# A change to a kernel

A Trainium2 kernel in raw Bass. Each change is traced through the code before it is run; then its result is given, and at the end why.

## The inputs

The reference program's inputs, by name, type and shape:

~~~text
x: float32 [12500, 16]
src: int32 [412500]
dst: int32 [412500]
edge_attr_16: float32 [412500, 16]
edge_type_8: int32 [412500]
edge_type_90: int32 [412500]
L0_gnn_Ws: float32 [16, 16]
L0_gnn_Wa: float32 [1, 48]
L0_gnn_weight: float32 [30, 16, 16]
L0_gnn_w_comp: float32 [90, 30]
L1_gnn_edge_emb: float32 [8, 256]
L1_gnn_w_ih: float32 [48, 16]
L1_gnn_w_hh: float32 [48, 16]
L1_gnn_b_ih: float32 [48]
L1_gnn_b_hh: float32 [48]
~~~

## The kernel

This version passes the check below. Parts that the changes do not touch are left out, as marked.

~~~python
import concourse.bass as bass
from concourse import mybir
from contextlib import ExitStack
F32 = mybir.dt.float32
F32R = mybir.dt.float32r
I32 = mybir.dt.int32
BF16 = mybir.dt.bfloat16
F16 = mybir.dt.float16
ALU = mybir.AluOpType
ACT = mybir.ActivationFunctionType
AX = mybir.AxisListType.X
P = 128
D = 16
EPS = 1e-5
CHUNK = 62
# ... lines 16 to 21 stand in the diff
        self.groups = GROUPS_OF[n]
        self.quads = len(self.groups)
        self.first = [sum(self.groups[:q]) for q in range(self.quads)]
        self.strips, self.mats, self.rows = strips, mats, rows
        self.share = sum(self.groups)
        self.own = CHUNK - self.share
        assert min(self.groups) > DUO and max(self.groups) == QUAD
# ... lines 29 to 34 stand in the diff
        return m * self.duos + (q * (QUAD // DUO) + duo + 1)
    def duo_columns(self, q, duo):
        return range(duo * DUO, min(duo * DUO + DUO, self.groups[q]))
# ... lines 38 to 44 stand in the diff
    CHUNKS = -(-EDGES // (P * CHUNK))
    CHUNKS += CHUNKS % 2
    COLS = CHUNKS * CHUNK
# ... lines 48 to 50 left out
    TILES = -(-NODES // P)
# ... lines 52 to 55 left out
    RD = D + 1
# ... lines 57 to 61 left out
    PICKS = TILES // 2
    assert TILES % 4 == 2 and 2 * RW <= 2 * CHUNK * 2 * D
# ... lines 64 to 69 stand in the diff
    BLOCKS = 5
    BLOCK_TILES = -(-TILES // BLOCKS)
    BLOCK_W = BLOCK_TILES * D
    PADDED = BLOCKS * BLOCK_TILES
    STACKS = 4
    STACK_TILES = PADDED // STACKS
    FIFTH, FIFTH_BITS = 205, 10
# ... lines 77 to 83 stand in the diff
    OWN_RUNS = TILES - STATE_RUNS - CAT_RUNS - SUM0_RUNS - 2 * SUM1_RUNS
    STRIP = 32
    assert TYPES <= STRIP
    LEFT_PARTS = (0, 0, 0, 1, 1, 1, 2, 2)
# ... lines 88 to 90 left out
    with ctx:
        def sb(name, shape, dt=F32):
            return ctx.enter_context(nc.sbuf_tensor(name, shape, dt))
        def ps(name, shape, dt=F32):
            return ctx.enter_context(nc.psum_tensor(name, shape, dt))
        def sem(name):
            return ctx.enter_context(nc.semaphore(name))
        def sems(name):
            return [sem(f"{name}_{h}") for h in range(2)]
        relation_dram = nc.dram_tensor("relation_mats", (D * RELS, D), F32).ap()
        table0 = nc.dram_tensor("relation_table", (TILES * P * RELS, RD), F32).ap()
# ... lines 102 to 107 stand in the diff
        x_tile = sb("x_tile", [P, 2, len(LEFT_PARTS), D], BF16)
        state = sb("state", [P, PADDED, D])
        cat = sb("cat", [P, 2, GROUP, 2 * D])
        src_sb = sb("src_sb", [P, COLS + 2 * CHUNK], I32)
        types_sb = sb("types_sb", [P, COLS + 2 * CHUNK], I32)
# ... lines 113 to 115 left out
        whole = sb("whole", [P, COLS])
        ident = sb("ident", [P, P])
# ... lines 118 to 124 left out
        mats = sb("mats", [RELS, D * D])
# ... lines 126 to 129 left out
        he_w = sb("he_w", [P, D])
        rel_rows = sb("rel_rows", [RELS, D, D])
# ... lines 132 to 144 stand in the diff
        parts_size = 3 * PADDED * D // 2
        work = sb("work", [P, max(work_at[-1], parts_size)])
# ... lines 147 to 166 left out
        he = sb("he", [P, 2, CHUNK, D])
        rows0 = sb("rows0", [P, 2, CHUNK, RD])
        rel_w = rows0[0:D, :, :, :].rearrange("p h c f -> p (h c f)")[:, 0:RW].rearrange("p (r f) -> p r f", f=RD)
        rows1 = rows0[:, :, :, 0:D]
        he_dot = sb("he_dot", [P, CHUNK, D])
        weighted = he_dot
        scanned = sb("scanned", [P, 2, CHUNK, 2 * D])
        scanned1 = scanned[:, :, :, :].rearrange("p h c f -> p h (c f)")[:, :, 0:CHUNK * D].rearrange(
# ... lines 175 to 180 stand in the diff
        bounds = sb("bounds", [P, 2])
# ... lines 182 to 201 left out
        first = sb("first", [P, 4])
# ... lines 203 to 228 left out
        ps_misc = ps("ps_misc", [P, 512])
# ... lines 230 to 250 left out
        he_in, he_used, he_tail = sems("he_in"), sems("he_used"), sem("he_tail")
        chunk_step = sem("chunk_step")
        scan0_set, scan0_out = sems("scan0_set"), sems("scan0_out")
        node_step = sem("node_step")
        dst_rows_out, holder_set, picked_ps = sem("dst_rows_out"), sem("holder_set"), sem("picked_ps")
        pick_step, run_row_set = sem("pick_step"), sem("run_row_set")
        runs_in, runs_step = sem("runs_in"), sem("runs_step")
        carry_step = sem("carry_step")
        ends_ps, carry_ps, carry_set, fixed = sem("ends_ps"), sem("carry_ps"), sem("carry_set"), sem("fixed")
        gather_begun = sem("gather_begun")
        group0_set, sums0_in, sums0_used = sems("group0_set"), sems("sums0_in"), sem("sums0_used")
        ln_step = sem("ln_step")
        var_set, std_set, y_set = sem("var_set"), sem("std_set"), sem("y_set")
        state_set = sem("state_set")
        yT_ps, yT_sb, t1_ps, t1_sb, t1_out = sem("yT_ps"), sem("yT_sb"), sem("t1_ps"), sem("t1_sb"), sems("t1_out")
        idx1_set, rows1_in, cont_set = sems("idx1_set"), sems("rows1_in"), sem("cont_set")
        scan1_set, scan1_out = sems("scan1_set"), sems("scan1_out")
        group1_set, sums1_in = sems("group1_set"), sems("sums1_in")
        m_set, mT_ps, mT_sb = sem("m_set"), sem("mT_ps"), sem("mT_sb")
        gates_ps, gates_set, pre_set, cand_set = sem("gates_ps"), sem("gates_set"), sem("pre_set"), sem("cand_set")
# ... lines 271 to 277 stand in the diff
        picked_set = sems("picked_set")
        products_ps, products_used, rows_made = sems("products_ps"), sems("products_used"), sems("rows_made")
        edge_in, edge_step, spread_set = sem("edge_in"), sem("edge_step"), sem("spread_set")
        summed, sums_sb, sums_out = sem("summed"), sem("sums_sb"), sem("sums_out")
        out_set, out_out = sems("out_set"), sems("out_out")
        block = ctx.enter_context(nc.Block())
        def wait_past(eng, signal, value):
            if not (isinstance(value, int) and value <= 0):
                eng.wait_ge(signal, value)
        def col(n):
            return bass.ds(n * CHUNK, CHUNK)
# ... lines 289 to 296 left out
        he_full = bass.AP(tensor=edge_attr.tensor, offset=edge_attr.offset,
# ... lines 298 to 301 left out
        table1_v = table1.rearrange("(t p r) f -> p t (r f)", p=P, r=TYPES)
        out_v = out[0:(TILES - 1) * P, :].rearrange("(t p) f -> p t f", p=P)
# ... lines 304 to 314 stand in the diff
            (runs_view(state[:, :, :].rearrange("p t f -> p (t f)"), STATE_RUNS), OWN_RUNS),
# ... lines 316 to 323 left out
        def out_of_order(eng):
            eng.wait_ge(order_flag, 1)
            return eng.If(eng.value_load(disorder[0:1, 0:1], min_val=0, max_val=1))
        WEIGHTS_IN, X_IN, EDGES_IN, LATE_IN, HE_IN = 4 * 16, 2 * 16, 12 * 16, 13 * 16, 16
        SUMS_IN = 16 * GROUP
        layers = [
            Layer(0, types_sb, RELS, RELS,
# ... lines 331 to 336 stand in the diff
                sp.dma_start(wcT[:, :], w_comp.rearrange("r b -> b r")).then_inc(weights_in, 16)
# ... lines 338 to 345 left out
                sp.dma_start(x_sb[0:TAIL, TILES - 1, :], x[(TILES - 1) * P:NODES, :]).then_inc(x_in, 16)
                sp.wait_ge(mats_sb, 1)
                sp.dma_start(relation_dram.rearrange("(i r) o -> r i o", r=RELS),
                             mats[:, :].rearrange("r (i o) -> r i o", o=D)).then_inc(mats_out, 16)
                sp.wait_ge(mats_out, 16)
                sp.dma_start(rel_w[:, :, 0:D], relation_dram.rearrange("(r i) o -> i r o", i=D)).then_inc(rel_in, 16)
                sp.dma_start(rel_rows[:, :, :], relation_dram.rearrange("(r i) o -> r i o", i=D)).then_inc(rel_in, 16)
# ... lines 353 to 358 stand in the diff
            def store_tile(t, k):
                sp.wait_ge(t0_sb, t + 1)
                sp.dma_start(table0_v[:, bass.ds(t, 1), :], t0_tiles[k].unsqueeze(1)).then_inc(t0_out[k], 16)
# ... lines 362 to 366 left out
            with nc.allow_non_contiguous_dma(reason="small weights, transposed once"):
                for k in range(2):
                    sp.dma_start(emb_sb[k * STRIP:k * STRIP + TYPES, :], edge_emb).then_inc(late_in, 16)
                sp.dma_start(type_w[:, :, :], edge_emb.rearrange("t (m h) -> h t m", h=D)).then_inc(late_in, 16)
# ... lines 371 to 375 left out
                for b, row, own in ((b_ih, 2 * D, 2 * D), (b_hh, 2 * D + 1, 3 * D)):
                    b = b.rearrange("(a g) -> a g", a=1)
                    sp.dma_start(gate_w[row:row + 1, 0:2 * D], b[:, 0:2 * D]).then_inc(late_in, 16)
# ... lines 379 to 391 stand in the diff
                sp.dma_start(he[0:P - 1, h, :, :], he_body[:, col(n), :]).then_inc(he_tail, 16)
                left = min(CHUNK, max(LAST - n * CHUNK, 1))
# ... lines 394 to 399 stand in the diff
                    wait_past(sp, spread_set, c + layer * COLS)
                    sp.dma_start(edge_row[:, 0:width].unsqueeze(1), rows[:, bass.ds(c, 1), :]).then_inc(edge_in, 16)
# ... lines 402 to 411 left out
            sp.wait_ge(rows0_used[1], PAIRS)
            sp.dma_start(types_sb[0:REST, 0:COLS], body[0:REST, :]).then_inc(types_in, 16)
# ... lines 414 to 419 stand in the diff
                    sp.dma_start(table1_v[:, tiles(i * 2 + h), :],
                                 t1_buf[:, h, :].rearrange("p (t f) -> p t f", t=GROUP)).then_inc(t1_out[h], 16)
# ... lines 422 to 427 stand in the diff
                    sp.wait_ge(out_set[h], i + 1)
                    sp.dma_start(out_v[:, tiles(i * 2 + h), :], out_buf[:, h, :, :]).then_inc(out_out[h], 16)
# ... lines 430 to 440 left out
        def _(pool):
            pool.memset(ident[:, :], 0.0).then_inc(consts_set, 1)
# ... lines 443 to 485 left out
            def pair(i):
                for h in range(2):
                    pool.wait_ge(idx0_set[h], i + 1)
                    wait_past(pool, rows0_used[h], i)
                    for k in range(4):
                        pool.wait_ge(t0_out[k], 16 * (TILES // 4 + (k >= 2)))
                    gather(rows0[:, h, :, :], table0, idx[:, h, :], layers[0].own, rows0_in[h],
                           beside_look_ups(layers[0], i * 2 + h))
# ... lines 494 to 498 left out
            def pair(i):
                for h in range(2):
                    pool.wait_ge(group0_set[h], i + 1)
                    wait_past(pool, sums0_used, i * 2 + (h - 1))
                    pool.wait_ge(fixed, 16)
                    gather(sums0[:, h, :, :], scan0, group_row[:, h, :], GROUP, sums0_in[h])
# ... lines 505 to 507 left out
            def pair(i):
                for h in range(2):
                    pool.wait_ge(idx1_set[h], i + 1)
                    wait_past(pool, scan1_set[h], i)
                    for half in range(2):
                        pool.wait_ge(t1_out[half], 16 * (GROUPS // 2))
                    gather(rows1[:, h, :, :], table1, idx[:, h, :], layers[1].own, rows1_in[h],
                           beside_look_ups(layers[1], i * 2 + h))
# ... lines 516 to 519 left out
            def pair(i):
                for h in range(2):
                    pool.wait_ge(group1_set[h], i + 1)
                    wait_past(pool, m_set, i * 2 + (h - 1))
                    pool.wait_ge(fixed, 32)
                    gather(sums1[:, h, :, :], scan1, group_row[:, h, :], GROUP, sums1_in[h])
# ... lines 526 to 529 left out
        def _(pe):
# ... lines 531 to 552 left out
            def pair(i):
                pick(i)
                for h in range(2):
                    pe.wait_ge(xT_sb, i * 2 + h + 1)
                    transpose_x(i * 2 + h + 1, 1 - h)
                    wait_past(pe, t0_sb, i * 2 + (h - 1))
                    for b in range(BANKS):
                        last = pe.matmul(ps_table[h][:, b, 0:BW], xT[:, h, :], rel_stack[:, b * BW:(b + 1) * BW],
                                         start=True, stop=True)
                    last.then_inc(t0_ps, 1)
# ... lines 563 to 569 left out
            pe.wait_ge(flags_set, 1)
            for k in range(2):
# ... lines 572 to 586 stand in the diff
                    pe.wait_ge(product_mats_set[lay.n], 1)
                    if lay.n == 1:
                        pe.wait_ge(node_parts_set, 1)
                        pe.wait_ge(t1_sb, GROUPS)
                columns = [(c, slice(c * P, (c + 1) * P)) for c in lay.duo_columns(q, duo)]
                before = (m, q - 1) if q > 0 else (m - 1, lay.quads - 1)
                wait_past(pe, picked_set[lay.n], lay.picks_done(*before, duo))
# ... lines 594 to 601 left out
            def products(lay, m, parity, q):
                wait_past(pe, products_used[lay.n], lay.quads_done(m, q - 1))
                b = lay.half(parity, q)
                for c in range(lay.groups[q]):
                    for k, mats_part in enumerate(lay.mats):
                        last = pe.matmul(by_type[:, c, :, :].rearrange("p o i -> p (o i)"),
                                         hot[0:lay.strips, b, BLOCKS, c * P:(c + 1) * P],
                                         mats_part, start=(k == 0), stop=(k == len(lay.mats) - 1))
# ... lines 610 to 623 stand in the diff
                    if not (last and h == 1):
                        chunk_by_products(layers[0], i * 2 + (h + 1), (h + 1) % 2, last)
# ... lines 626 to 629 left out
            def carries(layer, width):
                pe.wait_ge(carry_step, 1 + 3 * layer)
                pe.transpose(ps_misc[0:width, 0:P], last_state[:, 0:width], ident[:, :]).then_inc(ends_ps, 1)
                pe.wait_ge(carry_step, 3 + 3 * layer)
                pe.transpose(ps_misc[:, P:P + width], carryT[0:width, :], ident[0:width, 0:width]).then_inc(carry_ps, 1)
            carries(0, 2 * D)
            def sum_edges(layer, width):
                def add(c):
# ... lines 638 to 643 left out
                with out_of_order(pe):
                    add(0)
                    with pe.Fori(1, COLS - 1) as c:
# ... lines 647 to 653 stand in the diff
                    last = pe.transpose(bank[0:hi - lo, (k % 4) * P:(k % 4 + 1) * P],
                                        cat[:, h, k, lo:hi], ident[:, :])
                return last
            pe.wait_ge(late_in, LATE_IN)
            def pair(i):
                for h in range(2):
                    pe.wait_ge(y_set, i * 2 + h + 1)
                    turn(h, D, 2 * D).then_inc(yT_ps, 1)
                    pe.wait_ge(yT_sb, i * 2 + h + 1)
                    wait_past(pe, t1_sb, i * 2 + h)
                    for k in range(GROUP):
                        last = pe.matmul(ps_table[h][:, k // 4, (k % 4) * P:(k % 4 + 1) * P],
                                         catT[0:D, k * P:(k + 1) * P], type_cols, start=True, stop=True)
                    last.then_inc(t1_ps, 1)
# ... lines 668 to 671 left out
            def pair(i, last=False):
                for h in range(2):
                    if not (last and h == 1):
                        chunk_by_products(layers[1], i * 2 + (h + 1), (h + 1) % 2, last)
# ... lines 676 to 681 left out
            def pair(i):
                for h in range(2):
                    pe.wait_ge(m_set, i * 2 + h + 1)
                    turn(h, 0, 2 * D).then_inc(mT_ps, 1)
                    pe.wait_ge(mT_sb, i * 2 + h + 1)
                    wait_past(pe, pre_set, i * 2 + h)
                    for k in range(GROUP):
                        last = pe.matmul(ps_table[h][:, 0, k * 4 * D:(k + 1) * 4 * D],
                                         catT[:, k * P:(k + 1) * P], gate_w[:, :], start=True, stop=True)
                    last.then_inc(gates_ps, 1)
# ... lines 692 to 695 left out
        def _(act):
            with nc.allow_non_contiguous_dma(reason="one column"):
                act.wait_ge(pads_set, 1)
                act.wait_ge(rel_in, 32)
                for a, to, at in ((src, src_sb, 0), (type_90, types_sb, 0), (dst, dst_sb, 1)):
                    body, last = edge_views(a)
                    act.dma_start(to[0:REST, at:at + COLS], body[0:REST, :]).then_inc(edges_in, 16)
                    act.dma_start(to[REST:P - 1, at:at + COLS], body[REST:P - 1, :]).then_inc(edges_in, 16)
                    act.dma_start(to[P - 1:P, at:at + LAST], last).then_inc(edges_in, 16)
# ... lines 705 to 716 left out
            def four(i):
                for k in range(4):
                    table_tile(i * 4 + (k + 2), k % 2, k, i + (k >= 2))
# ... lines 720 to 736 stand in the diff
                               scale=-1.0).then_inc(match_set[lay.n], 1)
            def chunks_out(lay, stored, kept, scan_set, scan_out):
                for q in range(1, lay.quads):
                    one_hot(lay, 0, 0, q)
                one_hot(lay, 1, 1, 0)
                def pair(i, last=False):
                    for h in range(2):
                        m = i * 2 + (h + 1)
                        if not (last and h == 1):
                            for q in range(1, lay.quads):
                                one_hot(lay, m, 1 - h, q)
                        if not last:
                            one_hot(lay, m + 1, h, 0)
                        act.wait_ge(scan_set[h], i + 1)
                        act.dma_start(stored[:, col(i * 2 + h), :], kept[:, h, :, :]).then_inc(scan_out[h], 16)
# ... lines 752 to 758 left out
            def pair(i):
                for h in range(2):
                    act.wait_ge(var_set, i * 2 + h + 1)
                    act.activation(std[:, :], stat[:, 3, :], ACT.Sqrt).then_inc(std_set, 1)
                    act.wait_ge(y_set, i * 2 + h + 1)
                    act.copy(state[:, tiles(i * 2 + h), :], cat[:, h, :, D:2 * D]).then_inc(state_set, 1)
                    act.wait_ge(yT_ps, i * 2 + h + 1)
                    act.copy(catT[0:D, 0:4 * P], ps_misc[0:D, :])
                    act.copy(catT[0:D, 4 * P:GROUP * P], ps_hist[0:D, 0:(GROUP - 4) * P]).then_inc(yT_sb, 1)
                    act.wait_ge(t1_ps, i * 2 + h + 1)
                    wait_past(act, t1_out[h], i * 16)
                    act.copy(t1_buf[:, h, 0:4 * P], ps_table[h][:, 0, :])
                    act.copy(t1_buf[:, h, 4 * P:GROUP * P], ps_table[h][:, 1, 0:(GROUP - 4) * P]).then_inc(t1_sb, 1)
# ... lines 772 to 779 left out
            def pair(i, last=False):
                for h in range(2):
                    g = i * 2 + h
                    act.wait_ge(gates_ps, g + 1)
                    wait_past(act, gates_used, g)
                    act.activation(gates[:, :, :], gate_view(h)[:, :, 0:2 * D], ACT.Sigmoid).then_inc(gates_set, 1)
                    act.wait_ge(pre_set, g + 1)
                    act.activation(cand[:, :, :], tmp[:, :, :], ACT.Tanh).then_inc(cand_set, 1)
                    if not (last and h == 1):
                        rows_out(g + 1)
                    act.wait_ge(var_set, g + (GROUPS + 1))
                    act.activation(std[:, :], stat[:, 3, :], ACT.Sqrt).then_inc(std_set, 1)
# ... lines 792 to 797 left out
        def _(dve):
            prep_n = [0]
            def step(ins):
                prep_n[0] += 1
                ins.then_inc(prep, 1)
                dve.wait_ge(prep, prep_n[0])
# ... lines 804 to 823 left out
            def split(value, rest, parts):
                step(dve.tensor_copy(parts[0], value))
                step(dve.tensor_tensor(rest, value, parts[0], ALU.subtract))
                step(dve.tensor_copy(parts[1], rest))
                return dve.tensor_tensor(parts[2], rest, parts[1], ALU.subtract)
            def halve(value, top, halves):
# ... lines 830 to 838 stand in the diff
                             whole[:, 0:PADDED * D].rearrange("p (g f j) -> p g f j", g=STACKS, f=D),
                             [node_parts[:, k, :, :, :] for k in range(3)])
            dve.wait_ge(weights_in, WEIGHTS_IN)
            for k in range(3):
                last = dve.tensor_copy(WaB[:, k, :], WaT[:, k:k + 1].to_broadcast([D, P]))
            last.then_inc(wab_set, 1)
            dve.wait_ge(mats_ps, 1)
# ... lines 846 to 852 stand in the diff
            dve.wait_ge(x_in, X_IN)
            split_nodes(x_sb[:, :, :]).then_inc(x_parts_set, 1)
            def stack_tile(j, g):
                for part in range(3):
                    at, count = LEFT_PARTS.index(part), LEFT_PARTS.count(part)
# ... lines 858 to 873 left out
            def index(lay, n, h, done):
                edges = bass.ds(n * CHUNK, lay.own)
# ... lines 876 to 897 left out
            def count(i):
                nodes = bass.ds(i * 2, 2)
# ... lines 900 to 906 left out
                dve.tensor_reduce(counted[:, :], below[:, :, :], AX, ALU.add).then_inc(pick_step, 1)
                done(3)
                dve.tensor_tensor(found[:, :].unsqueeze(2), pick_bank[:, :, CHUNKS:PICK], counted[:, :].unsqueeze(2),
                                  ALU.add).then_inc(pick_step, 1)
# ... lines 911 to 913 left out
            def pair(i, j, of_four, last=False):
                for h in range(2):
                    dve.wait_ge(xT_ps, i * 2 + h + 1)
                    stack_tile(j, of_four * 2 + h)
                    if h == 0:
                        count(i)
# ... lines 920 to 926 stand in the diff
                      [rel_mats[:, k, :, :] for k in range(2)]).then_inc(product_mats_set[0], 1)
# ... lines 928 to 933 left out
            def target_order():
# ... lines 935 to 938 left out
                dve.tensor_tensor(ordered[:, 0:1], ordered[:, 2:3], ordered[:, 3:4], ALU.mult).then_inc(order_set, 1)
            def first_targets():
                step(dve.tensor_copy(first[:, 0:1], dst_sb[:, 1:2]))
# ... lines 942 to 948 stand in the diff
                        pair(j * 2 + (of_four - 1), j, of_four)
            hold(0)
            pair(0, 0, 1)
            tiles_from(1, 5)
            relation_parts()
            tiles_from(5, 9)
# ... lines 955 to 961 stand in the diff
            pair(PICKS - 1, STACK_TILES - 1, 1, True)
# ... lines 963 to 983 left out
            ROW_STEPS, KEY_STEPS = 1, 3
            def keys(lay, m, parity, base):
                edges = bass.ds(m * CHUNK + lay.own, lay.share)
                own = slice(0, lay.share)
# ... lines 988 to 1003 stand in the diff
                                  ALU.is_equal).then_inc(keys_set[lay.n], 1)
            def make_rows(lay, m, half, q, base, between):
                size, own = lay.groups[q], lay.first[q]
                for duo in range(QUAD // DUO):
                    columns = lay.duo_columns(q, duo)
# ... lines 1009 to 1014 stand in the diff
                                      hot_tile[:, half, own + lo:own + hi, :].unsqueeze(2).to_broadcast(
                                          [P, hi - lo, D, BLOCK_TILES]), ALU.mult).then_inc(picked_set[lay.n], 1)
                sources = source[:, own:own + size, :]
                dve.wait_ge(picked_set[lay.n], lay.picks_done(m, q, 1))
                dve.tensor_reduce(sources, picked[:, 0:size, :, :], AX, ALU.add).then_inc(match_step[lay.n], 1)
                dve.wait_ge(match_step[lay.n], base + 1)
                wait_past(dve, rows_made[lay.n], lay.quads_done(m, q - 1))
                dve.wait_ge(products_ps[lay.n], lay.quads_done(m, q))
                dve.tensor_tensor(by_in[:, 0:size, :, :], by_type[:, 0:size, :, :],
                                  sources.unsqueeze(2).to_broadcast([P, size, D, D]),
                                  ALU.mult).then_inc(products_used[lay.n], 1)
                dve.wait_ge(products_used[lay.n], lay.quads_done(m, q))
                dve.tensor_reduce(lay.rows[:, half, lay.own + own:lay.own + own + size, 0:D],
                                  by_in[:, 0:size, :, :], AX, ALU.add).then_inc(rows_made[lay.n], 1)
            def score_rows(lay, m, half):
                own = lay.share
# ... lines 1031 to 1036 left out
            def chunk_rows(lay, m, parity, last, between=lambda q: None):
                steps = m * (lay.quads * ROW_STEPS + KEY_STEPS) + KEY_STEPS
                for q in range(lay.quads):
                    base = steps + q * ROW_STEPS
                    if q == lay.quads - 3 and not last:
                        keys(lay, m + 1, 1 - parity, base)
                    if q >= lay.quads - 3 and not last:
                        base = base + KEY_STEPS
# ... lines 1045 to 1080 left out
            def pair(i, last=False):
                for h in range(2):
                    def with_quad(q):
                        if q == 0:
                            wait_past(dve, scan0_set[1 - h], i + h)
                            edge_scores(i, h)
                        if q == 1:
                            weigh_messages(i, h)
                        scan_some(h, SCAN_WITH[q])
                    if last and h == 1:
                        for q in range(layers[0].quads):
                            with_quad(q)
                    else:
                        chunk_rows(layers[0], i * 2 + (h + 1), 1 - h, last, with_quad)
# ... lines 1095 to 1101 stand in the diff
                    marks = whole[:, 0:count * CHUNK].rearrange("p (t c) -> p t c", c=CHUNK)
                    dve.wait_ge(runs_in, 16 * TILES)
                    dve.tensor_tensor(marks, rows, nodes, ALU.is_le).then_inc(runs_step, 1)
                    runs_done(4 * n + 1)
                    dve.tensor_reduce(up_to[:, own], marks, AX, ALU.add).then_inc(runs_step, 1)
                    runs_done(4 * n + 2)
                    dve.tensor_tensor(marks, rows, nodes, ALU.is_equal).then_inc(runs_step, 1)
# ... lines 1109 to 1115 stand in the diff
                dve.tensor_scalar(up_to[:, :], up_to[:, :], float(-1 - ROWS), None, ALU.add).then_inc(runs_step, 1)
                runs_done(base + 2)
                dve.tensor_tensor(up_to[:, :], up_to[:, :], has[:, :], ALU.mult).then_inc(runs_step, 1)
# ... lines 1119 to 1130 left out
            def carries(layer, width, kept, all_scanned):
                dve.wait_ge(all_scanned, PAIRS)
# ... lines 1133 to 1212 left out
            def pair(i):
                for h in range(2):
# ... lines 1215 to 1224 left out
                    dve.tensor_tensor(tmp[:, :, :], tmp[:, :, :], sums0[:, h, :, 0:D], ALU.add).then_inc(sums0_used, 1)
                    dve.wait_ge(sums0_used, g + 1)
# ... lines 1227 to 1241 stand in the diff
                dve.wait_ge(scan0_out[h], 16 * PAIRS)
                dve.wait_ge(t1_out[h], 16 * (GROUPS // 2))
            dve.wait_ge(yT_sb, GROUPS)
            def pair(i, last=False):
                for h in range(2):
                    n = i * 2 + h
                    def with_quad(q):
# ... lines 1249 to 1251 left out
                        if q == 1:
                            dve.wait_ge(cont_set, n + 1)
                            dve.wait_ge(rows_made[1], layers[1].quads_done(n, layers[1].quads - 1))
                            dve.wait_ge(rows1_in[h], i * (16 * layers[1].own) + 16 * layers[1].own)
# ... lines 1256 to 1281 left out
            def pair(i, last=False):
                for h in range(2):
# ... lines 1284 to 1303 left out
                    dve.tensor_tensor(val[:, :, :], val[:, :, :], old, ALU.add).then_inc(ln_step, 1)
# ... lines 1305 to 1315 left out
def kernel(**inputs):
# ... lines 1317 to 1320 left out
    arrays, args = {}, []
    for name in INPUTS:
# ... lines 1323 to 1328 stand in the diff
~~~

## The check

Each version is built for the chip and then run in the instruction-level simulator with its race detector on. The run must end, and the outputs must be finite and agree with the reference within bounds. A version can fail by a data race, a semaphore race, a deadlock, NaN or inf, wrong values, a read of memory that it has not written, or a refusal by the build. The simulator fills memory that was never written with NaN and refuses most reads of bytes that still belong to an earlier tile.

## Change 1, to the kernel above

~~~diff
--- before.py
+++ after.py
@@ -16,6 +16,8 @@
 QUAD, DUO = 4, 2
 GROUPS_OF = ((4, 4, 4, 4, 4, 4), (4, 4, 4, 4, 4, 3, 3))
 LEAD = 2
+SHARE = max(sum(groups) for groups in GROUPS_OF)
+SLOTS = 3
 class Layer:
     def __init__(self, n, edge_types, kinds, strips, mats, rows):
         self.n, self.edge_types, self.kinds = n, edge_types, kinds
@@ -29,6 +31,16 @@
         self.duos = self.quads * (QUAD // DUO)
     def columns_before(self, k):
         return min(self.share, -(-k * self.share // self.own) + LEAD)
+    def at(self, parity, q):
+        return parity * self.quads + q
+    def slot(self, parity, q):
+        return self.at(parity, q) % SLOTS
+    def slot_free(self, m, parity, q):
+        at, cycle = self.at(parity, q), 2 * self.quads
+        before = next(k for k in range(1, cycle + 1) if (at - k) % cycle % SLOTS == at % SLOTS)
+        return m * self.quads + (q + 1 - before)
+    def row_at(self, q):
+        return (SHARE - self.share + self.first[q]) * P, self.groups[q] * P
     def half(self, parity, q):
         return (parity * self.quads + q) % 2
     def picks_done(self, m, q, duo):
@@ -38,7 +50,7 @@
     def quads_done(self, m, q):
         return m * self.quads + (q + 1)
 def build(nc, x, src, dst, edge_attr, type_8, type_90, Ws, Wa, weight, w_comp,
-          edge_emb, w_ih, w_hh, b_ih, b_hh, out):
+          edge_emb, w_ih, w_hh, b_ih, b_hh, src_rows, rows_8, rows_90, out):
     NODES, EDGES = x.shape[0], src.shape[0]
     RELS, BASES = w_comp.shape
     TYPES = edge_emb.shape[0]
@@ -64,6 +76,7 @@
     assert TILES % GROUP == 0 and GROUPS % 2 == 0 and CHUNK % 2 == 0 and RW % BANKS == 0 and BW <= 512
     assert 0 < LAST <= COLS and TILES <= P
     PAIRS = CHUNKS // 2
+    KEYS_BY = 15
     SUM_BANKS = 7
     SUM_TILES = TILES // SUM_BANKS
     assert TILES % SUM_BANKS == 0 and SUM_TILES * 2 * D <= 512 and TILES * 2 * D <= COLS
@@ -77,7 +90,6 @@
     assert PADDED == TILES + 2 and PADDED % STACKS == 0
     assert all(t * FIFTH >> FIFTH_BITS == t // BLOCKS for t in range(PADDED))
     assert BLOCK_W <= 512 and DUO < BANKS and DUO * D * D <= 512
-    SHARE = max(sum(groups) for groups in GROUPS_OF)
     STATE_RUNS = TILES * D // CHUNK
     CAT_RUNS = 2 * GROUP * 2 * D // CHUNK
     SUM0_RUNS, SUM1_RUNS = 2 * GROUP * 2 * D // CHUNK, 2 * GROUP * D // CHUNK
@@ -102,6 +114,7 @@
         table1 = nc.dram_tensor("type_table", (TILES * P * TYPES, D), F32).ap()
         scan0 = nc.dram_tensor("scanned_0", (ROWS + 1, 2 * D), F32).ap()
         scan1 = nc.dram_tensor("scanned_1", (ROWS + 1, D), F32).ap()
+        key_rows = nc.dram_tensor("key_rows", (CHUNKS, SHARE * P), F16).ap()
         dst_rows = nc.dram_tensor("target_rows", (P * CHUNKS, CHUNK), I32).ap()
         x_sb = sb("x_sb", [P, PADDED, D])
         node_halves = sb("node_halves", [P, 2, BLOCKS, D, BLOCK_TILES], F32R)
@@ -132,13 +145,16 @@
         rel_mats = sb("rel_mats", [RELS, 2, D, D], F32R)
         emb_sb = sb("emb_sb", [2 * STRIP, D * D])
         type_mats = sb("type_mats", [P, D * D], F32R)
-        ident_f16 = sb("ident_f16", [P, P], F16)
         less_key = sb("less_key", [P, BLOCKS])
         type_i = sb("type_i", [P, 1], I32)
         less_type = sb("less_type", [P, 2])
         match_i = sb("match_i", [P, 2, SHARE], I32)
-        match_cols = sb("match_cols", [P, 2, 2, SHARE], F16)
         hot = sb("hot", [P, 2, BLOCKS + 1, QUAD * P], F32R)
+        SLOT = QUAD * P // 2 + QUAD * P
+        MARKS = (COLS - SLOTS * SLOT) // CHUNK
+        ring = whole[:, COLS - SLOTS * SLOT:COLS].rearrange("p (s w) -> p s w", s=SLOTS)
+        ring_keys = [ring[:, s, 0:QUAD * P // 2].bitcast(F16) for s in range(SLOTS)]
+        ring_types = [ring[:, s, QUAD * P // 2:SLOT].bitcast(I32) for s in range(SLOTS)]
         src_w = sb("src_w", [P, D])
         work_sizes = [2 * SHARE * BLOCK_TILES, SHARE * D, SHARE * D]
         work_at = [sum(work_sizes[:k]) for k in range(len(work_sizes) + 1)]
@@ -175,6 +191,11 @@
             "p h (c f) -> p h c f", f=D)
         t0_tiles = [t0_buf[:, 0, :], t0_buf[:, 1, :]] + [
             scanned[:, :, :, :].rearrange("p h c f -> p (h c f)")[:, k * RW:(k + 1) * RW] for k in range(2)]
+        KEYS = CHUNKS * SHARE
+        assert KEYS <= 2 * CHUNK * D and KEYS <= 2 * CHUNK * RD and KEYS // 2 <= CHUNK * D
+        src_flat = he[:, :, :, :].rearrange("p h c f -> p (h c f)")[:, 0:KEYS].bitcast(I32)
+        key_work = rows0[:, :, :, :].rearrange("p h c f -> p (h c f)")[:, 0:KEYS].bitcast(I32)
+        key_flat = he_dot[:, :, :].rearrange("p c f -> p (c f)")[:, 0:KEYS // 2].bitcast(F16)
         starts = sb("starts", [P, PICK], I32)
         starts_lo = sb("starts_lo", [P, PICK], I32)
         samples = sb("samples", [P, 2, PICK], BF16)
@@ -271,7 +292,10 @@
         gates_used = sem("gates_used")
         product_mats_set, node_parts_set = sems("product_mats_set"), sem("node_parts_set")
         match_step = sems("match_step")
-        keys_set, match_ps, match_sb, match_set = sems("keys_set"), sems("match_ps"), sems("match_sb"), sems("match_set")
+        keys_set, match_sb, match_set = sems("keys_set"), sems("match_sb"), sems("match_set")
+        src_rows_in, key_rows_set, key_rows_out = sem("src_rows_in"), sem("key_rows_set"), sem("key_rows_out")
+        whole_free = sem("whole_free")
+        ring_in = [sem(f"ring_in_{k}") for k in range(2 * max(len(groups) for groups in GROUPS_OF))]
         types_in = sem("types_in")
         score_step, rows_scored = sem("score_step"), sem("rows_scored")
         looked_up = sems("looked_up")
@@ -304,11 +328,13 @@
         type_cols = type_w[:, :, :].rearrange("h t m -> h (t m)")
         xT_bank = ps_misc[:, 0:P // 2].bitcast(BF16)
         score_ps = ps_table[1][:, 0, :]
-        match_bank = ps_misc[:, :].bitcast(F16).rearrange("p (k e) -> p k e", k=2)
         sum_banks = [ps_table[h][:, b, :] for h in range(2) for b in range(BANKS)] + [ps_misc[:, :]]
         pick_bank = ps_hist[:, PICK_AT:PICK_AT + 2 * P // 2].rearrange("p (t k) -> p t k", t=2)
         def runs_view(rows, count):
             return rows.bitcast(I32)[:, 0:count * CHUNK].rearrange("p (t c) -> p t c", c=CHUNK)
+        def in_parts(rows, first_tile):
+            return [(rows[:, k:min(k + MARKS, rows.shape[1]), :], first_tile + k)
+                    for k in range(0, rows.shape[1], MARKS)]
         run_parts = [
             (own_runs[:, 0:OWN_RUNS // 2, :], 0),
             (own_runs[:, OWN_RUNS // 2:OWN_RUNS, :], OWN_RUNS // 2),
@@ -331,6 +357,13 @@
                   [rel_mats[:, k, :, :].rearrange("r o i -> r (o i)") for k in range(2)], rows0),
             Layer(1, types_sb, TYPES, P, [type_mats[:, :]], rows1),
         ]
+        def spread_quad(eng, lay, m, parity, q):
+            wait_past(eng, match_sb[lay.n], lay.slot_free(m, parity, q))
+            at, count = lay.row_at(q)
+            s, landed = lay.slot(parity, q), ring_in[lay.at(parity, q)]
+            for rows, place in ((key_rows, ring_keys[s]), ((rows_90, rows_8)[lay.n], ring_types[s])):
+                eng.dma_start(place[:, 0:count], rows[bass.ds(m, 1), at:at + count].to_broadcast([P, count])
+                              ).then_inc(landed, 16)
         @block.sync
         def _(sp):
             with nc.allow_non_contiguous_dma(reason="small weights, transposed once"):
@@ -353,6 +386,7 @@
                 sp.wait_ge(rel_parts_set, 1)
                 for k in range(len(RIGHT_PARTS)):
                     sp.dma_start(rel_stack[k * D:(k + 1) * D, :], rel_parts[:, RIGHT_PARTS[k], :]).then_inc(stack_in, 16)
+            sp.dma_start(src_flat, src_rows).then_inc(src_rows_in, 16)
             sp.wait_ge(edges_in, EDGES_IN)
             sp.dma_start(dst_rows.rearrange("(p k) c -> p (k c)", k=CHUNKS), dst_sb[:, 1:1 + COLS]
                          ).then_inc(dst_rows_out, 16)
@@ -379,13 +413,21 @@
                     sp.dma_start(gate_w[row:row + 1, own:own + D], b[:, 2 * D:3 * D]).then_inc(late_in, 16)
                 sp.dma_start(scan0[ROWS:ROWS + 1, :], zero_row[:, :]).then_inc(late_in, 16)
                 sp.dma_start(scan1[ROWS:ROWS + 1, :], zero_row[:, 0:D]).then_inc(late_in, 16)
-            def pair(i):
-                for h in range(2):
-                    wait_past(sp, he_used[h], i)
-                    sp.dma_start(he[:, h, :, :], he_full[:, col(i * 2 + h), :]).then_inc(he_in[h], 16)
-            pair(0)
+            def edges(i, h):
+                wait_past(sp, he_used[h], i)
+                sp.dma_start(he[:, h, :, :], he_full[:, col(i * 2 + h), :]).then_inc(he_in[h], 16)
+            def spread_chunk(lay, m, parity, first=0):
+                for q in range(first, lay.quads):
+                    spread_quad(sp, lay, m, parity, q)
+            sp.wait_ge(key_rows_set, 1)
+            for h in range(2):
+                edges(0, h)
+            spread_chunk(layers[0], 0, 0, SLOTS)
+            spread_chunk(layers[0], 1, 1)
             with sp.Fori(1, FULL // 2) as i:
-                pair(i)
+                for h in range(2):
+                    edges(i, h)
+                    spread_chunk(layers[0], i * 2 + h, h)
             for n in range(FULL, CHUNKS):
                 h = n % 2
                 sp.wait_ge(he_used[h], n // 2)
@@ -394,6 +436,7 @@
                 at = min(n * CHUNK, LAST - left)
                 sp.wait_ge(he_tail, 16 * (n - FULL + 1))
                 sp.dma_start(he[P - 1:P, h, 0:left, :], he_last[:, at:at + left, :]).then_inc(he_in[h], 16)
+                spread_chunk(layers[0], n, h)
             def sum_edges(layer, scan, width):
                 rows = scan[0:ROWS, :].rearrange("(p c) f -> p c f", c=COLS)
                 def load(c):
@@ -414,6 +457,8 @@
             sp.dma_start(types_sb[REST:P - 1, 0:COLS], body[REST:P - 1, :]).then_inc(types_in, 16)
             sp.dma_start(types_sb[P - 1:P, 0:LAST], last).then_inc(types_in, 16)
             sum_edges(0, scan0, 2 * D)
+            for q in range(SLOTS):
+                spread_quad(sp, layers[1], 0, 0, q)
             def pair(i):
                 for h in range(2):
                     sp.wait_ge(t1_sb, i * 2 + h + 1)
@@ -422,6 +467,11 @@
             pair(0)
             with sp.Fori(1, GROUPS // 2) as i:
                 pair(i)
+            spread_chunk(layers[1], 0, 0, SLOTS)
+            spread_chunk(layers[1], 1, 1)
+            with sp.Fori(1, PAIRS) as i:
+                for h in range(2):
+                    spread_chunk(layers[1], i * 2 + h, h)
             sum_edges(1, scan1, D)
             def pair(i):
                 for h in range(2):
@@ -572,15 +622,6 @@
                 last = pe.matmul(ps_misc[0:2 * D, k * P:(k + 1) * P], flag_cols[:, k, :], ident[:, :],
                                  start=True, stop=True)
             last.then_inc(flags_ps, 1)
-            def spread_quad(lay, m, parity, q):
-                pe.wait_ge(keys_set[lay.n], m + 1)
-                wait_past(pe, match_sb[lay.n], m * lay.quads + q)
-                for k in range(2):
-                    for c in range(lay.groups[q]):
-                        at = lay.first[q] + c
-                        last = pe.transpose(match_bank[:, k, c * P:(c + 1) * P],
-                                            match_cols[:, parity, k, at:at + 1].to_broadcast([P, P]), ident_f16[:, :])
-                last.then_inc(match_ps[lay.n], 1)
             def look_up(lay, m, parity, q, duo):
                 pe.wait_ge(match_set[lay.n], lay.quads_done(m, q))
                 if isinstance(m, int) and m == 0 and q == 0:
@@ -610,14 +651,9 @@
                 last.then_inc(products_ps[lay.n], 1)
             def chunk_by_products(lay, m, parity, last):
                 for q in range(lay.quads):
-                    if q < lay.quads - 1:
-                        spread_quad(lay, m, parity, q + 1)
-                    elif not last:
-                        spread_quad(lay, m + 1, 1 - parity, 0)
                     for duo in range(QUAD // DUO):
                         look_up(lay, m, parity, q, duo)
                     products(lay, m, parity, q)
-            spread_quad(layers[0], 0, 0, 0)
             chunk_by_products(layers[0], 0, 0, False)
             def pair(i, last=False):
                 for h in range(2):
@@ -647,7 +683,6 @@
                         add(c)
                     add(COLS - 1)
             sum_edges(0, 2 * D)
-            spread_quad(layers[1], 0, 0, 0)
             def turn(h, lo, hi):
                 for k in range(GROUP):
                     bank = ps_misc if k < 4 else ps_hist
@@ -720,17 +755,27 @@
             for k in range(2):
                 table_tile(k, k, k + 2, 0)
             four(0)
-            with act.Fori(1, TILES // 4) as i:
+            with act.Fori(1, KEYS_BY) as i:
                 four(i)
+            act.wait_ge(key_rows_set, 1)
+            act.dma_start(key_rows.rearrange("m e -> (m e)").rearrange("(p c) -> p c", p=P), key_flat
+                          ).then_inc(key_rows_out, 16)
+            with act.Fori(KEYS_BY, TILES // 4) as i:
+                four(i)
+            act.wait_ge(key_rows_out, 16)
+            act.wait_ge(whole_free, 1)
+            for q in range(SLOTS):
+                spread_quad(act, layers[0], 0, 0, q)
             def one_hot(lay, m, parity, q):
                 quad = m * lay.quads + q
-                act.wait_ge(match_ps[lay.n], quad + 1)
+                s = lay.slot(parity, q)
+                act.wait_ge(ring_in[lay.at(parity, q)], m * 16 + (lay.n * PAIRS * 32 - parity * 16 + 32))
                 wait_past(act, products_ps[lay.n], lay.quads_done(m, q - 2))
                 b = lay.half(parity, q)
                 edges = slice(0, lay.groups[q] * P)
                 for g in range(BLOCKS):
-                    act.activation(hot[:, b, g, edges], match_bank[:, 0, edges], ACT.Abs, bias=less_key[:, g:g + 1])
-                act.activation(hot[:, b, BLOCKS, edges], match_bank[:, 1, edges], ACT.Abs,
+                    act.activation(hot[:, b, g, edges], ring_keys[s][:, edges], ACT.Abs, bias=less_key[:, g:g + 1])
+                act.activation(hot[:, b, BLOCKS, edges], ring_types[s][:, edges], ACT.Abs,
                                bias=less_type[:, lay.n:lay.n + 1]).then_inc(match_sb[lay.n], 1)
                 act.wait_ge(match_sb[lay.n], quad + 1)
                 act.activation(hot[:, b, :, edges], hot[:, b, :, edges].bitcast(F32), ACT.Relu, bias=ones[:, 0:1],
@@ -830,9 +875,9 @@
                 step(dve.tensor_scalar(top.bitcast(I32), value.bitcast(I32), -(1 << 12), None, ALU.bitwise_and))
                 step(dve.tensor_copy(halves[0], top))
                 return dve.tensor_tensor(halves[1], value, top, ALU.subtract)
-            def halve_nodes(nodes, lo=0, hi=BLOCK_TILES):
+            def halve_nodes(nodes, top, lo=0, hi=BLOCK_TILES):
                 return halve(nodes.rearrange("p (j g) f -> p g f j", g=BLOCKS)[:, :, :, lo:hi],
-                             whole[:, 0:PADDED * D].rearrange("p (g f j) -> p g f j", g=BLOCKS, f=D)[:, :, :, lo:hi],
+                             top[:, 0:PADDED * D].rearrange("p (g f j) -> p g f j", g=BLOCKS, f=D)[:, :, :, lo:hi],
                              [node_halves[:, k, :, :, lo:hi] for k in range(2)])
             def split_nodes(nodes):
                 return split(nodes.rearrange("p (j g) f -> p g f j", g=STACKS),
@@ -846,7 +891,6 @@
             dve.tensor_copy(mats[:, :], ps_misc[0:RELS, 0:D * D]).then_inc(mats_sb, 1)
             dve.wait_ge(consts_set, 2)
             dve.tensor_copy(ident_bf[:, :], ident[:, :])
-            dve.tensor_copy(ident_f16[:, :], ident[:, :])
             dve.tensor_copy(less_type[:, 0:1], less_key[:, 0:1])
             step(dve.tensor_scalar(type_i[:, :], node_id[:, 0:1], STRIP - 1, None, ALU.bitwise_and))
             dve.tensor_scalar(less_type[:, 1:2], type_i[:, :], -1.0, None, ALU.mult)
@@ -920,7 +964,7 @@
                         if not last:
                             hold(i + 1)
             def relation_parts():
-                step(halve_nodes(x_sb[:, :, :]))
+                step(halve_nodes(x_sb[:, :, :], whole))
                 dve.wait_ge(rel_parts_set, 1)
                 halve(rel_rows[:, :, :].rearrange("r i o -> r o i"),
                       whole[0:RELS, 0:D * D].rearrange("r (o i) -> r o i", i=D),
@@ -942,7 +986,14 @@
                 step(dve.tensor_scalar(whole[:, :], dst_sb[:, 1:1 + COLS], first[:, 0:1], None, ALU.is_equal))
                 step(dve.tensor_reduce(first[:, 1:2], whole[:, :], AX, ALU.add))
                 dve.tensor_tensor(fix_row[:, :], run_start[:, :], first[:, 1:2], ALU.add)
-                dve.tensor_scalar(first[:, 2:3], first[:, 1:2], float(COLS), None, ALU.is_equal)
+                dve.tensor_scalar(first[:, 2:3], first[:, 1:2], float(COLS), None, ALU.is_equal).then_inc(whole_free, 1)
+            def edge_keys():
+                dve.wait_ge(src_rows_in, 16)
+                step(dve.tensor_scalar(key_work, src_flat, P.bit_length() - 1, None, ALU.logical_shift_right))
+                step(dve.tensor_scalar(key_work, key_work, float(FIFTH), None, ALU.mult))
+                step(dve.tensor_scalar(key_work, key_work, FIFTH_BITS, None, ALU.logical_shift_right))
+                dve.scalar_tensor_tensor(out=key_flat, in0=key_work, scalar=-float(BLOCKS * P), in1=src_flat,
+                                         op0=ALU.mult, op1=ALU.add).then_inc(key_rows_set, 1)
             def tiles_from(lo, hi):
                 with dve.Fori(lo, hi) as j:
                     for of_four in range(2):
@@ -955,7 +1006,9 @@
             target_scores()
             tiles_from(9, 13)
             target_order()
-            tiles_from(13, 17)
+            tiles_from(13, KEYS_BY)
+            edge_keys()
+            tiles_from(KEYS_BY, 17)
             first_targets()
             tiles_from(17, STACK_TILES - 1)
             pair(PICKS - 2, STACK_TILES - 1, 0)
@@ -988,16 +1041,12 @@
                 dve.tensor_scalar(match_i[:, 0, own], src_sb[:, edges], P.bit_length() - 1, None,
                                   ALU.logical_shift_right).then_inc(match_step[lay.n], 1)
                 dve.wait_ge(match_step[lay.n], base + 1)
-                wait_past(dve, match_ps[lay.n], (m - 1) * lay.quads)
-                dve.tensor_copy(match_cols[:, parity, 1, own], lay.edge_types[:, edges])
                 dve.tensor_scalar(match_i[:, 1, own], match_i[:, 0, own], float(FIFTH), None, ALU.mult
                                   ).then_inc(match_step[lay.n], 1)
                 dve.wait_ge(match_step[lay.n], base + 2)
                 dve.tensor_scalar(match_i[:, 1, own], match_i[:, 1, own], FIFTH_BITS, None,
                                   ALU.logical_shift_right).then_inc(match_step[lay.n], 1)
                 dve.wait_ge(match_step[lay.n], base + 3)
-                dve.scalar_tensor_tensor(out=match_cols[:, parity, 0, own], in0=match_i[:, 1, own],
-                                         scalar=-float(BLOCKS * P), in1=src_sb[:, edges], op0=ALU.mult, op1=ALU.add)
                 dve.tensor_tensor(hot_tile[:, parity, own, :],
                                   match_i[:, 1, own].unsqueeze(2).to_broadcast([P, lay.share, BLOCK_TILES]),
                                   iota_i[:, 0:BLOCK_TILES].unsqueeze(1).to_broadcast([P, lay.share, BLOCK_TILES]),
@@ -1009,6 +1058,8 @@
                     lo, hi = columns[0], columns[-1] + 1
                     if duo == 1:
                         between(q)
+                    if duo == 0 and q == 0:
+                        dve.wait_ge(keys_set[lay.n], m + 1)
                     dve.wait_ge(looked_up[lay.n], m * lay.share + (own + hi))
                     dve.tensor_tensor(picked[:, lo:hi, :, :],
                                       ps_banks[:, lo:hi, 0:BLOCK_W].rearrange("p t (f j) -> p t f j", f=D),
@@ -1095,7 +1146,8 @@
             def end_rows():
                 def runs_done(k):
                     dve.wait_ge(runs_step, k)
-                for n, (rows, first_tile) in enumerate(run_parts):
+                mark_parts = [part for rows, first_tile in run_parts for part in in_parts(rows, first_tile)]
+                for n, (rows, first_tile) in enumerate(mark_parts):
                     count = rows.shape[1]
                     own = slice(first_tile, first_tile + count)
                     nodes = node_id[:, own].unsqueeze(2).to_broadcast([P, count, CHUNK])
@@ -1109,7 +1161,7 @@
                     runs_done(4 * n + 3)
                     dve.tensor_reduce(has[:, own], marks, AX, ALU.max).then_inc(runs_step, 1)
                     runs_done(4 * n + 4)
-                base = 4 * len(run_parts)
+                base = 4 * len(mark_parts)
                 dve.scalar_tensor_tensor(out=up_to[:, :], in0=run_row[:, :], scalar=float(CHUNK), in1=up_to[:, :],
                                          op0=ALU.mult, op1=ALU.add).then_inc(runs_step, 1)
                 runs_done(base + 1)
@@ -1227,15 +1279,16 @@
                     dve.tensor_tensor(val[:, :, :], tmp[:, :, :], x_sb[:, tiles(g), :], ALU.add).then_inc(ln_step, 1)
                     done(2)
                     layernorm(lambda k: done(2 + k), g, cat[:, h, :, D:2 * D]).then_inc(y_set, 1)
+            free = scanned[:, 0, :, :].rearrange("p c f -> p (c f)")
             EARLY = (GROUPS - 2) * GROUP // BLOCKS
             pair(0)
             with dve.Fori(1, GROUPS // 2 - 1) as i:
                 pair(i)
             dve.wait_ge(state_set, GROUPS - 2)
-            step(halve_nodes(state[:, :, :], 0, EARLY))
+            step(halve_nodes(state[:, :, :], free, 0, EARLY))
             pair(GROUPS // 2 - 1)
             dve.wait_ge(state_set, GROUPS)
-            halve_nodes(state[:, :, :], EARLY, BLOCK_TILES).then_inc(node_parts_set, 1)
+            halve_nodes(state[:, :, :], free, EARLY, BLOCK_TILES).then_inc(node_parts_set, 1)
             dve.wait_ge(node_parts_set, 1)
             for h in range(2):
                 group_rows(h, h, group1_set)
@@ -1323,6 +1376,17 @@
         a = np.ascontiguousarray(inputs[name])
         arrays[f"in_{name}"] = a
         args.append(nc.dram_tensor(f"in_{name}", a.shape, mybir.dt.from_np(a.dtype), kind="ExternalInput").ap())
+    edges = inputs["src"].shape[0]
+    chunks = -(-edges // (P * CHUNK))
+    chunks += chunks % 2
+    rows_of = {"src": (P, chunks * SHARE), "edge_type_8": (chunks, SHARE * P), "edge_type_90": (chunks, SHARE * P)}
+    for name, shape in rows_of.items():
+        a = np.zeros(P * chunks * CHUNK, inputs[name].dtype)
+        a[0:edges] = inputs[name]
+        a = a.reshape(P, chunks, CHUNK)[:, :, CHUNK - SHARE:].transpose(1, 2, 0)
+        a = np.ascontiguousarray(a.reshape(shape))
+        arrays[f"rows_{name}"] = a
+        args.append(nc.dram_tensor(f"rows_{name}", a.shape, mybir.dt.from_np(a.dtype), kind="ExternalInput").ap())
     result = nc.dram_tensor("result", inputs["x"].shape, F32, kind="ExternalOutput").ap()
     build(nc, *args, result)
     return run_bass_kernel_spmd(nc, [arrays], core_ids=[0]).results[0]["result"]
~~~

### Trace

1. The diff in order.
- Constants: `SHARE` moves to module level and `SLOTS = 3` is new.
- `Layer`: `at`, `slot`, `slot_free` and `row_at` are added.
- `build`: takes `src_rows, rows_8, rows_90`. `KEYS_BY = 15` and DRAM `key_rows` are added.
- SBUF: `ident_f16` and `match_cols` go. `ring` is cut from the end of `whole`, with `ring_keys` (F16) and `ring_types` (I32). `src_flat`, `key_work` and `key_flat` alias `he`, `rows0` and `he_dot`.
- Semaphores: `match_ps` goes; `src_rows_in`, `key_rows_set`, `key_rows_out`, `whole_free` and the list `ring_in` come.
- `match_bank` goes; `in_parts` and a DMA `spread_quad` come.
- SP: loads `src_rows`, and spreads chunks beside the `he` loads, after `sum_edges(0)` and before `sum_edges(1)`.
- PE: the transposing `spread_quad` and its calls go.
- ACT: writes `key_rows`, spreads the first three quads, and `one_hot` reads the ring.
- DVE: `halve_nodes` takes a scratch; `edge_keys` and a `keys_set` wait are added; `keys` loses two writes; `end_rows` works in parts.
- Host: three rearranged arrays.

2. Shapes. Layer 0 has groups (4,4,4,4,4,4), so `quads` = 6, `share` = 24. Layer 1 has (4,4,4,4,4,3,3), so `quads` = 7, `share` = 26. `SHARE` = 26. `row_at` for layer 0 starts at (26 - 24)*128 = 256, which is chunk column 38, its `own`. Layer 1 starts at 0, column 36. The host takes columns `CHUNK - SHARE` = 36 onward. The rows line up; `(rows_90, rows_8)[lay.n]` also agrees with the `type_90` load for layer 0 and the argument order.

3. Slot reuse. In layer 0 the cycle is 12, a multiple of 3, so `before` = 3 everywhere. At m=0, q=3 the wait is `match_sb[0]` >= 0+(4-3) = 1, meaning quad 0 is done. In layer 1 the cycle is 14. For `at` = 0: k=1 gives 13%3 = 1, k=2 gives 12%3 = 0, so `before` = 2 and the wait is m*7-1, the completion of quad index m*7-2, which held slot 0. For `at` = 2 the previous holder of slot 2 is `at` 11, so `before` = 5. The reuse arithmetic is right in both layers.

4. Is `whole` free when the ring is first written? ACT waits `whole_free`, incremented after `first_targets` has reduced `whole` through `step`. `end_rows` then uses at most `MARKS * CHUNK` columns, and `MARKS = (COLS - SLOTS * SLOT) // CHUNK` keeps it below the ring. `state` halving no longer uses `whole`; it uses `free`, 62*32 = 1984 columns of `scanned`. The DMA out of that half must be over: DVE has consumed `sums0`, gathered from `scan0` only after `fixed`, so the stored rows must already have landed for that gather to be valid. The lines that raise `fixed` are left out.

5. `edge_keys` aliases. `src_flat` in `he` is guarded by `src_rows_in`, and SP waits `key_rows_set` before the first `he` load. `key_work` over `rows0` overlaps `rel_w`, but `relation_parts` has already waited `rel_parts_set` on DVE. Pool's gathers into `rows0` wait for all `t0_out`, hence for table tiles that DVE stacks after `edge_keys`. `key_flat` in `he_dot` is read by the ACT DMA; ACT waits `key_rows_out` before spreading, so DVE's `looked_up` wait in the first chunk comes after it. `key_rows_set` sits on the last write of `key_flat`. These close.

6. Does the ACT-SP handshake for `key_rows` hang? ACT waits `key_rows_set` after its loop to 15; DVE raises it after `tiles_from(13, KEYS_BY)`. SP waits for it only after its earlier stores. SP's first spread at q=3 needs `match_sb[0]` = 1, and ACT's own three spreads feed that. No cycle appears in layer 0.

7. The ring semaphores in layer 0. `one_hot` has
`act.wait_ge(ring_in[lay.at(parity, q)], m * 16 + (lay.n * PAIRS * 32 - parity * 16 + 32))`.
Each spread issues two DMAs of 16, so +32. For m=0, parity 0: 32. For m=1, parity 1: 16-16+32 = 32. For m=2: 64. For the last chunk m = 2*PAIRS-1: 32*PAIRS. Each (parity, q) is spread PAIRS times, so `ring_in[0..11]` ends layer 0 at 32*PAIRS. The DMA page of the Trainium skill says only a full count shows all data landed, and here both DMAs' full counts are required. Layer 0 agrees.

8. The same in layer 1. The term `lay.n * PAIRS * 32` assumes every semaphore already holds 32*PAIRS from layer 0. Is that so for all 14? The list has 2*7 = 14 entries. Layer 0 with `quads` = 6 reaches `at(1, 5)` = 6+5 = 11 at most. Layer 1 reaches `at(1, 5)` = 12 and `at(1, 6)` = 13. Nothing in layer 0 increments `ring_in[12]` or `ring_in[13]`; `ring_in` is new and its only increment is `.then_inc(landed, 16)` in `spread_quad`.

9. Running it. Layer 1, m=0: `ring_in[0..6]` needs 32*PAIRS+32, and gets it. m=1, q=0..4 uses entries 7..11, which held 32*PAIRS, so they pass. m=1, q=5 uses `ring_in[12]`: wait value 16 + (32*PAIRS - 16 + 32) = 32*PAIRS+32. The count after SP's spread of that quad is 32. Even if every layer 1 spread ran, its total would be 32*PAIRS, still 32 short.

10. Can later spreads still arrive? ACT is stopped in `one_hot`, so `match_sb[1]` stays at 7+5 = 12. SP's `slot_free` waits soon exceed 12, so SP stops too. PE waits `match_set[1]`, DVE waits `looked_up[1]`, and no engine can move.

11. Weighing. The scratch aliases have order lines, with `free` in `scanned` partly resting on unseen lines. The wait on `ring_in[12]` cannot be met on any schedule and is reached at chunk 1 of layer 1. The forecast is a hang there, with ACT on a semaphore offset that layer 0 never supplied.

Verdict before the run: it deadlocks (chance of passing: 3 in 100).

### Result

The version deadlocked.

~~~text
DeadlockException: Deadlock detected!
simulate(): machine quiescent with 8 timeline(s) still parked — deadlock:
  Core 0: ACT waits for SP, SP waits for ACT.
  The program has branches, so an instruction said to be still to come may never run.
  Core 0: ACT is stuck at I-8136 (EventSemaphore, just before kernel.py:777): ring_in_12 (Sem224) is 32 and must be >= 864. SP I-672 (DMACopy, kernel.py:365) would add 16, but comes 59 instructions after I-12715, where SP is stuck; 1 more instruction would add to it.
  Core 0: SP is stuck at I-12715 (FusedRegOps, just before kernel.py:365): match_sb_1 (Sem205) is 12 and must be >= 13. ACT I-8142 (Activation, kernel.py:778) would add 1, but comes 6 instructions after I-8136, where ACT is stuck; 29 more instructions would add to it.
  Core 0: PL is stuck at I-2358 (EventSemaphore, just before kernel.py:510): looked_up_1 (Sem230) is 46 and must be >= 47. PE I-5766 (Matmult, kernel.py:639) would add 1, but comes 10 instructions after I-5756, where PE is stuck; 109 more instructions would add to it.
  Core 0: DVE is stuck at I-11542 (TensorTensor, kernel.py:1064): looked_up_1 (Sem230) is 46 and must be >= 48. PE I-5766 (Matmult, kernel.py:639) would add 1, but comes 10 instructions after I-5756, where PE is stuck; 109 more instructions would add to it.
  Core 0: PE is stuck at I-5756 (EventSemaphore, just before kernel.py:639): match_set_1 (Sem207) is 12 and must be >= 13. ACT I-8144 (Activation, kernel.py:781) would add 1, but comes 7
~~~

## Trying a fix

Steps 8 and 9 hold: ACT waits for `ring_in_12` >= 864, which is 32*26 + 32, while the count is 32, exactly chunk 1's two DMAs. The layer 0 offset of 832 must apply only to entries below `2 * layers[0].quads`; `ring_in_13` needs the same cure.

~~~diff
--- before.py
+++ after.py
@@ -770,5 +770,7 @@
                 quad = m * lay.quads + q
                 s = lay.slot(parity, q)
-                act.wait_ge(ring_in[lay.at(parity, q)], m * 16 + (lay.n * PAIRS * 32 - parity * 16 + 32))
+                at = lay.at(parity, q)
+                landed = lay.n * PAIRS * 32 if at < 2 * layers[0].quads else 0
+                act.wait_ge(ring_in[at], m * 16 + (landed - parity * 16 + 32))
                 wait_past(act, products_ps[lay.n], lay.quads_done(m, q - 2))
                 b = lay.half(parity, q)
~~~

Entries 12 and 13 are now awaited at 32 for chunk 1 and 832 for chunk 51, exactly what their 26 spreads supply; entries 0 to 11 keep the offset that layer 0 gave them. The patch adds no storage and no semaphore. What remains is a fault in the part of layer 1 that the hang hid, such as a race over the ring or over `free`, but the printed slot arithmetic and order lines agree. Chance of passing: 87 in 100.

The patched version passed the check.

The run confirms that the offset, limited to entries below `2 * layers[0].quads`, lets layer 1 finish and the outputs agree; the patched version was not run on a chip. The patch cures the fault: only the wait targets of entries 12 and 13 change, and no order, overlap or part of the change is given up. The same mend could stand as a method of `Layer`, beside `slot_free`.

## Why change 1 failed

The rule comes from the code: a `wait_ge` target must count only increments that this semaphore really receives. An offset for an earlier phase holds only for the entries which that phase raised.

Before the change, the wait was `act.wait_ge(match_ps[lay.n], quad + 1)`. Each layer had its own semaphore, which started from 0, so nothing was carried over between layers with 6 and 7 quads.

A chip would hang too, though this was not run there: the code can never supply the missing increments, and the Trainium skill's page on debugging hangs lists an unsatisfiable set of semaphore waits as a cause.

The trace in hindsight. Steps 8 and 9 decided it, and step 10 foresaw where SP, PE and DVE would stop. It did not name Pool, which stopped on `looked_up_1` as well.

The first run got through layer 0 and the first quads of layer 1, which fits steps 3, 6 and 7. It stopped too early to clear what follows. The patched version did finish, and it keeps the aliases of steps 4 and 5 as they are. Step 4 rested on the left-out lines that raise `fixed`, as it said. Step 5's claim about `rel_w` leans on left-out lines that raise `rel_parts_set`.

To carry over. When two phases with different counts share a list of semaphores, and a later wait adds an offset for earlier increments, check every index used by the larger phase for whether the smaller phase ever raised it.
